# A change to a kernel

A Trainium2 kernel in raw Bass. Each change is traced through the code before it is run; then its result is given, and at the end why.

## The inputs

From the reference program:

~~~python
kernel_name = 'mk_adaln_ffn_d2_seqx_r8_7a10b1'
~~~

The reference program's inputs, by name, type and shape:

~~~text
x: float32 [128, 32, 128]
cond_8: float32 [128, 8]
L0_cond_W_base: float32 [128, 128]
L0_cond_b_base: float32 [128]
L0_cond_As: float32 [8, 16, 128]
L0_cond_Bs: float32 [8, 128, 16]
L0_ffn_weight: float32 [128, 128]
L0_ffn_gamma: float32 [128]
L0_ffn_beta: float32 [128]
L1_cond_skill_gate: float32 [8, 128, 512]
L1_cond_skill_up: float32 [8, 128, 512]
L1_cond_skill_down: float32 [8, 512, 128]
L1_cond_shared_gate: float32 [128, 512]
L1_cond_shared_up: float32 [128, 512]
L1_cond_shared_down: float32 [512, 128]
L1_ffn_w_gate: float32 [384, 128]
L1_ffn_w_up: float32 [384, 128]
L1_ffn_w_down: float32 [128, 384]
~~~

## The kernel

This version passes the check below. Parts that the changes do not touch are left out, as marked.

~~~python
from contextlib import ExitStack
import concourse.bass as bass
from concourse import mybir
F32 = mybir.dt.float32
F32R = mybir.dt.float32r
BF16 = mybir.dt.bfloat16
I32 = mybir.dt.int32
I16 = mybir.dt.int16
U16 = mybir.dt.uint16
U32 = mybir.dt.uint32
ALU = mybir.AluOpType
ACT = mybir.ActivationFunctionType
X = mybir.AxisListType.X
XY = mybir.AxisListType.XY
ADD, SUB, MUL = ALU.add, ALU.subtract, ALU.mult
T = 32
E = 8
PT = 16
NT = 30
WIDE = 6
NARROW = 14
NM = WIDE + NARROW
NSLOT = PT * NT
XR = 4
DW = 136
RM = 12582912.0
J0 = 2
WRING = 5
class Waits:
    def __init__(self, e):
        self.e, self.passed = e, {}
    def wait_ge(self, sem, n):
        if n > self.passed.get(sem.name, 0):
            self.e.wait_ge(sem, n)
            self.passed[sem.name] = n
def program(nc, x, cond, Wb, bb, As, Bs, fw, gamma, beta, sg, su, sd, hg, hu, hd, wg, wu, wd, out):
    ctx = ExitStack()
    with ctx:
        base = 16512
        off = [base]
        def at(name, shape, dt, o=None):
            n = 2 if dt in (BF16, I16, U16) else 4
            for d in shape[1:]:
                n *= d
            n = (n + 31) // 32 * 32
            if o is None:
                o = off[0]
                off[0] += n
            assert o + n <= 229344, (name, o + n)
            return nc.alloc_sbuf_tensor_at(name, shape, dt, offset=o)
        def sem(name):
            return ctx.enter_context(nc.semaphore(name))
        ps = ctx.enter_context(nc.psum_tensor("ps", [128, 4096], F32))
        bank = [ps[:, 512 * i:512 * i + 512] for i in range(8)]
        X1 = at("X1", [128, T, 128], F32)
        WT = at("WT", [128, 2, 2, 512], F32R, base)
        identF = at("identF", [128, 128], F32)
        WQ = at("WQ", [128, 9, 128], F32)
        S = at("S", [128, 192], F32)
# ... lines 60 to 64 left out
        WD = at("WD", [128, 2, E * 512], F32R)
        Wr = at("Wr", [128, 3, 2, 2, 512], F32R)
        RX = off[0]
        XT = at("XT", [128, 2, T, 128], F32R)
        C = at("C", [128, T * DW], F32)
        RH = off[0]
# ... lines 71 to 74 left out
        RQ = off[0]
# ... lines 76 to 78 left out
        RS = off[0]
        SHh = [at(f"SHh{m}", [128, 512], F32R) for m in range(2)]
        SHl = [at(f"SHl{m}", [128, 512], F32R) for m in range(2)]
        SD = at("SD", [128, 2, 512], F32R)
# ... lines 83 to 98 left out
        stg = at("stg", [128, 8, 512], F32)
# ... lines 100 to 119 left out
        ST = at("ST", [128, 2, 8], F32)
        KC = at("KC", [128, 8], F32)
        assert off[0] <= RH, off[0] - RH
        off[0] = RH
        wst = at("wst", [128, WRING, 2, 512], F32R)
        WbTh = at("WbTh", [128, 128], F32R)
        WbTl = at("WbTl", [128, 128], F32R)
        AsTh = at("AsTh", [128, 128], F32R)
        AsTl = at("AsTl", [128, 128], F32R)
        BT = at("BT", [128, 128], F32)
        w2T = at("w2T", [128, 128], F32)
        grow = at("grow", [1, 3, 128], F32)
        KS = at("KS", [128, 4, 2, 12], F32)
        RT = at("RT", [128, 8, 8], F32)
# ... lines 134 to 145 left out
        U = at("U", [128, 3, 4096], F32, R1 + 49152)
        G = at("G", [128, 3, 4096], F32, RH)
        tS = at("tS", [128, 4, 1024], F32, R1)
        U_i = at("U_i", [128, 3, 4096], I16, R1)
        UA = at("UA", [128, 12, 1024], I16, R1 + 16384)
# ... lines 151 to 154 left out
        xscr = nc.dram_tensor("xscr", (128, T * 128), F32, kind="Internal").ap()
        wscr = nc.dram_tensor("wscr", (E * 128, 2048), F32, kind="Internal").ap()
        s_cond, s_as, s_wb, s_bs = sem("s_cond"), sem("s_as"), sem("s_wb"), sem("s_bs")
        s_x = [sem(f"s_x{i}") for i in range(5)]
        s_rows, s_fw, s_wq = sem("s_rows"), sem("s_fw"), sem("s_wq")
        s_stg = [sem(f"s_stg{i}") for i in range(8)]
        s_wst = [sem(f"s_wst{i}") for i in range(WRING)]
        s_wr = [sem(f"s_wr{i}") for i in range(3)]
        s_wz, d_ov = sem("s_wz"), sem("d_ov")
        s_xs = [sem(f"s_xs{i}") for i in range(2)]
        s_xr, s_ob, s_zero = sem("s_xr"), sem("s_ob"), sem("s_zero")
        k_const, d_const = sem("k_const"), sem("d_const")
        p_xt, p_wt, p_rows, p_hid, p_z, p_var, p_rst, p_route, p_w2 = (
            sem(n) for n in ("p_xt", "p_wt", "p_rows", "p_hid", "p_z", "p_var", "p_rst", "p_route", "p_w2"))
        a_exp, a_xh, a_wt, a_rows, a_sq, a_zg, a_beta, a_whi = (
            sem(n) for n in ("a_exp", "a_xh", "a_wt", "a_rows", "a_sq", "a_zg", "a_beta", "a_whi"))
        d_xl, d_wt, d_rows, d_hid, d_var, d_xn, d_mx1 = (
            sem(n) for n in ("d_xl", "d_wt", "d_rows", "d_hid", "d_var", "d_xn", "d_mx1"))
        d_rt, d_w2, d_hot, d_absw, d_place, d_parts, d_tern, d_ord, d_et = (
            sem(n) for n in ("d_rt", "d_w2", "d_hot", "d_absw", "d_place", "d_parts", "d_tern", "d_ord", "d_et"))
        k_tab, d_tab, p_tab = sem("k_tab"), sem("d_tab"), sem("p_tab")
        k_wlo, k_rst = sem("k_wlo"), sem("k_rst")
        d_col, p_max, d_top = sem("d_col"), sem("p_max"), sem("d_top")
        d_sc = sem("d_sc")
        a_q, d_q, p_q, d_x1, p_x1t, a_xt, d_xt = (
            sem(n) for n in ("a_q", "d_q", "p_q", "d_x1", "p_x1t", "a_xt", "d_xt"))
        a_wdh, k_wdl, a_wt2 = sem("a_wdh"), sem("k_wdl"), sem("a_wt2")
        p_sg, p_su, a_sg, d_sh, a_shh, d_shl, k_shl, p_sd, a_sy, d_sy = (
# ... lines 183 to 195 left out
        QSC, XSC, XIV, XPQ = 1, 2, 3, 4
        GSC, GIV, GIX, GPQ, GPR, USC, UIV, UIX = range(5, 13)
        YSC, YIV, YIX, OUS, OUR, OSC, ORC, OIX = range(13, 21)
        RMC, ONE = S4[:, 36:37], S4[0:1, 40:41]
        A0, A1, AZ, AV, AR = (bank[0], bank[1]), bank[2], bank[3], bank[4], (bank[5], bank[7])
        BG, BU, BY, BX = (bank[0], bank[1]), (bank[2], bank[3]), (bank[4], bank[5]), (bank[6], bank[7])
        NG, NR, HK = 2 * E, 2 * E + 3, 4 * J0
        IOTA, PART, TRI0, IDENT, TRI, CTR, HALVES, MEAN, NONE, PLACES = 3, 4, 5, 6, 7, 8, 9, 10, 11, 12
        SPLITS = (0, 2, 2, 2, 2, 2, 2, 2, 2, 3, 0, 0)
        LARGEST = {10: 0, 12: 1, 14: 2, 18: 3, 22: 4, 26: 5, 30: 6, 33: 7}
        WDS = {8: (0,), 10: (1, 2), 11: (3, 4)}
        WTURN = (20, 22, 24)
        SPAN = {"": slice(0, 512), "a": slice(0, 256), "b": slice(256, 512)}
        def stored(k):
            return 16 * len(range(k, NG, WRING))
        WHY = "made from the slots' rows alone"
        def on_pool(m):
            return m < 4 or (HK <= m <= 29 and m % 2 == 0)
        def low_at(m):
            return (k_shl if on_pool(m) else d_shl), sum(on_pool(x) == on_pool(m) for x in range(m + 1))
        def c_there(j):
            return (a_ci, j + 1) if j < 3 else (k_ci, j - 2)
        def c_low_there(j):
            return (k_xcl, j // 2 - 1) if j in (5, 7) else (d_xcl, (1, 2, 3, 4, 5, 0, 6)[j])
        def cols(j):
            return slice(512 * j, 512 * j + 512)
        def wide_c(A):
            return A.rearrange("p (t b) -> p t b", t=4)
        def group(j):
            return C[:, 4 * DW * j:4 * DW * (j + 1)].rearrange("p (t b) -> p t b", t=4)[:, :, 0:128]
        def spot(r):
            return C[:, bass.ds(r, T, step=DW)]
        def place(n):
            return (n if n < HK else n + 2) % 4
        def half(q, h):
            return slice(256 * (q % 2) + 128 * h, 256 * (q % 2) + 128 * h + 128)
        TILES = [16, 17, 0, 18, 19, 1, 20, 21, 2, 22, 23, 3, 24, 25, 4, 26, 27, 5, 28, 29]
        def size(i):
            return 16 if TILES[i] < 16 else 12
        def pair(s):
            return s % 2
        def rows(A, s, b=0):
            return A[:, 2 * b:2 * b + 2, 0:T * size(s // 2)]
        def x_half(a, j):
            return XT[:, a, 4 * j:4 * j + 4, :].rearrange("p t b -> p (t b)")
        SX, IX, SU, IU, SG_, IG, SGQ, S2, I2, S3, I3, SXQ, SGR, TMP, MXC, MXG, MXU, MX2, MX3, RC = range(44, 64)
        GM, UM, G2M, OM = 66, 78, 90, 104
        def col(k):
            return S[:, k:k + 1]
        def slot(s):
            return ps[:, 1024 * s:1024 * s + 1024]
        def sloti(s):
            return slot(s).bitcast(I32)
        def pc(p):
            return slice(1024 * p, 1024 * p + 1024)
        HALF = {"": slice(0, 1024), "a": slice(0, 512), "b": slice(512, 1024)}
        ORDER = [(q, jp) for jp in range(4) for q in range(3)]
        PIECE = [4 * q + jp for q, jp in ORDER]
        POOLED = (3, 6, 9)
# ... lines 255 to 257 left out
        PE_ORDER = "u0 u1 gt gsp u2 u3 u4 u5 u6 u7 u8 u9 u10 u11 ut usp".split()
        ACT_ORDER = ("e0 e1 q0 e2 s0 e3 e4 q1 e5 s1 q2 e6 s2 e7 s3 e8 q4 e9 s4 e10 q5 e11 s5 q7 s6 q8 s7 q10 s8 A4 s9 A7 "
                     "s10 q11 A2 s11a A10 s11b A5 A1 A9 A8 A3 A6 A0 Q0 Q1 Q2 Q3 Q4 Q5 Q6 Q7 Q8 Q9 Q10 A11 Q11").split()
        DVE_ORDER = ("gtop gsc r0 r1 r2 r3 y0 m0 r5 r4 y1 r6 m1 y2 r8 r7 r9 y4 r10 r11 um y5 utop m2 usc m4 y7 m3 m5 y8 m7 "
                     "m6 m8 y10 m10 y11b y11a m9 m11a m11b").split()
        POOL_ORDER = "q6 t0 q3 t1 t2 q9 t3 t4 y3 t5 t6 t7 y6 t8 t9 t10 y9 t11a t11b v0 v1 v2 v3 v4 v5 v6 v7 v8 v9 v10 v11".split()
        OF = {0: 2, 1: 3, 2: 2, 4: 3, 5: 2, 7: 1, 8: 3, 10: 2, 11: 0}
        def nth(order, step):
            return sum(k[0] == step[0] and k[1:2].isdigit() for k in order[:order.index(step) + 1])
        def pooled_nth(step):
            return sum(k[0] == step[0] and int(k[1:]) in POOLED for k in POOL_ORDER[:POOL_ORDER.index(step) + 1] if k[1:].isdigit())
        def part(j, a_, b_):
            return ps[:, 1536 * (j % 2):1536 * (j % 2) + 1536].bitcast(I32).rearrange("p (q n) -> p q n", q=3)[:, :, 128 * a_:128 * b_]
        PARTS = [(0, 1, 2, 3, 4), (0, 2, 4)] + 6 * [(0, 4)]
        OPARTS = [sum(len(x) - 1 for x in PARTS[:j + 1]) for j in range(8)]
        def o_part(j, t):
            return (OPARTS[j - 1] if j else 0) + sum(x <= t for x in PARTS[j][:-1])
        def home(j, t):
            return bank[0 if (j, t // 2) == (7, 1) else 6 + j % 2]
        block = ctx.enter_context(nc.Block())
        @block.tensor
        def _(e):
            w = Waits(e)
            def turn(o_, i_):
                return e.transpose(o_, i_, identF[:, :])
            def mm(o_, l, r, start=True, stop=True):
                return e.matmul(o_, l, r, start=start, stop=stop, skip_group_check=True)
            def busy(k, B, w_, x_):
                for _ in range(k):
                    mm(B, w_, x_)
            def turn_max(k, B, src):
                w.wait_ge(d_col, k + 1)
                turn(B[0:1, 0:128], src).then_inc(p_max, 1)
            def spread_max(k, B):
                w.wait_ge(d_top, k + 1)
                mm(B[:, 128:129], ONE.broadcast_to([1, 128]), S4[0:1, 41 + k:42 + k]).then_inc(p_max, 1)
# ... lines 294 to 297 left out
            turn(bank[6][:, 384:512], w2r[:, :]).then_inc(p_w2, 1)
            def hidden(i):
                b = i % 3
                w.wait_ge(a_xh, i + 1)
                w.wait_ge(d_wt, 1)
                if i >= 1:
                    w.wait_ge(d_hid, i)
                mm(A1, AsTh[:, :], xTh[:, b, :], True, False)
                mm(A1, AsTl[:, :], xTh[:, b, :], False, False)
                w.wait_ge(d_xl, i + 1)
                mm(A1, AsTh[:, :], xTl[:, b, :], False, True).then_inc(p_hid, 1)
            def turns(i):
                w.wait_ge(s_x[0 if i == 0 else (i + 2) // 2], 16)
                if i >= 2:
                    w.wait_ge(d_xl, i - 1)
                for t in range(4):
                    last = turn(A0[i % 2][:, 128 * t:128 * t + 128], X1[:, 4 * i + t, :])
                last.then_inc(p_xt, 1)
            for n in range(12):
# ... lines 317 to 331 left out
                if n == 2:
                    hidden(1)
                    w.wait_ge(s_bs, 16)
                    mm(AV[:, 0:128], bsr[:, :], ctr[:, :]).then_inc(p_rows, 1)
                    w.wait_ge(d_rows, 2)
                    w.wait_ge(a_wt, 2)
# ... lines 338 to 355 left out
                if n == 1:
                    w.wait_ge(d_hot, 1)
                    w.wait_ge(k_const, TRI)
                    mm(bank[6][:, 0:8], tri[:, :], S[:, 64:72])
                    mm(bank[6][:, 8:16], ones[:, :], S[:, 64:72]).then_inc(p_route, 1)
                if n == 4:
                    w.wait_ge(d_absw, 1)
                    mm(bank[6][:, 16:17], ones[:, :], S[:, 10:11]).then_inc(p_route, 1)
                if n == 6:
                    w.wait_ge(d_place, 2)
                    mm(bank[6][0:1, 0:NSLOT], bcF[:, :], Pm[:, :]).then_inc(p_route, 1)
                if n == 8:
                    w.wait_ge(d_parts, 2)
                    w.wait_ge(d_ord, 1)
                    mm(bank[6][:, 18:20], ones[:, :], S[:, 46:48])
                    turn(bank[6][:, 384:512], tpos[:, :]).then_inc(p_route, 1)
                if n > 2 and n - 1 < 8:
                    hidden(n - 1)
                i = n - 2
                if 0 <= i < 8:
# ... lines 376 to 378 left out
                    if i >= 1:
                        w.wait_ge(d_var, i)
                    for t in range(4):
                        last = mm(AV[:, t:t + 1], sq[:, i % 2, 128 * t:128 * t + 128], KC[:, 4:5])
                    last.then_inc(p_var, 1)
                i = n - 3
                if 0 <= i < 8:
                    w.wait_ge(k_rst, i + 1)
                    w.wait_ge(d_rows, 3)
                    if i >= 2:
                        w.wait_ge(d_xn, i - 1)
                    for t in range(4):
                        B = A0[1] if i == 7 and t >= 2 else AR[i % 2]
# ... lines 392 to 400 left out
            w.wait_ge(d_tab, 1)
            w.wait_ge(d_var, 8)
            mm(bank[4][0:1, 0:NSLOT], ones[:, 0:1], tmpQ[:, :]).then_inc(p_tab, 1)
            w.wait_ge(k_tab, 3)
            mm(bank[3][:, 0:NSLOT], ones[:, :], tmpP[:, :], True, False)
            mm(bank[3][:, 0:NSLOT], ones[:, :], iof[:, :], False, True).then_inc(p_tab, 1)
            def shared_up(n):
                j, q, b = n // 4, n % 4, n % 2
                ws = slice(128 * q, 128 * q + 128)
                w.wait_ge(d_xt, j + 1)
                w.wait_ge(k_wlo, NR)
                if n >= 2:
                    w.wait_ge(a_sg, n - 1)
# ... lines 414 to 423 left out
            def shared_down(m):
                j, q = m // 4, m % 4
                k = 0 if j < J0 else j % 2
                ws = slice(128 * q, 128 * q + 128)
                w.wait_ge(*low_at(m))
                if q == 0 and j == 1:
                    w.wait_ge(a_sy, 1)
                if q == 0 and j >= 4:
                    w.wait_ge(d_sy, j - 3)
                mm(BY[k], SD[:, 0, ws], Hh[:, m % 4, :], q == 0, False)
                mm(BY[k], SD[:, 1, ws], Hh[:, m % 4, :], False, False)
                mm(BY[k], SD[:, 0, ws], Hl[:, m % 4, :], False, q == 3).then_inc(p_sd, 1)
# ... lines 436 to 472 left out
            def down(s):
                i, h = divmod(s, 2)
                n = T * size(i)
                Z = BY[i % 2][:, 0:n]
# ... lines 477 to 614 left out
        def _(e):
            w = Waits(e)
            def cp(o_, i_):
                return e.tensor_copy(o_, i_)
            def tt(o_, a, b, op):
                return e.tensor_tensor(o_, a, b, op)
            def ts(o_, a, s1, s2, op0, op1=ALU.bypass):
                return e.tensor_scalar(o_, a, s1, s2, op0, op1)
            def stt(o_, a, s, b, op0, op1):
                return e.scalar_tensor_tensor(out=o_, in0=a, scalar=s, in1=b, op0=op0, op1=op1)
            def red(o_, i_, op, absv=False):
                return e.tensor_reduce(o_, i_, X, op, apply_absolute_value=absv)
            def low(o_, a, hi):
                return tt(o_, a, hi.bitcast(F32), SUB)
            def top(k, B):
                w.wait_ge(p_max, 2 * k + 1)
                red(S4[0:1, 41 + k:42 + k], B[0:1, 0:128], ALU.max).then_inc(d_top, 1)
            routed = 0
            def step(ins):
                nonlocal routed
                ins.then_inc(d_rt, 1)
                routed += 1
                return routed
# ... lines 638 to 641 left out
            ts(w2r[:, :].rearrange("b (e r) -> b e r", e=E),
               S[:, 0:8].rearrange("b (e a) -> b e a", a=1).broadcast_to([128, E, 16]), 2.0, None, MUL).then_inc(d_w2, 1)
            w.wait_ge(p_w2, 1)
            cp(w2T[:, :], bank[6][:, 384:512]).then_inc(d_w2, 1)
# ... lines 646 to 653 left out
            def narrow(i):
                b = i % 3
                w.wait_ge(a_xh, i + 1)
                if i >= 3:
                    w.wait_ge(p_z, i - 2)
                low(xTl[:, b, :], A0[i % 2], xTh[:, b, :]).then_inc(d_xl, 1)
            def hidden(i):
                w.wait_ge(p_hid, i + 1)
                w.wait_ge(d_w2, 2)
                if i >= 2:
                    w.wait_ge(p_z, i - 1)
                tt(hs[:, i % 2, :].rearrange("p (t b) -> p t b", t=4), A1.rearrange("p (t b) -> p t b", t=4),
                   w2T[:, :].rearrange("p (a b) -> p a b", a=1).broadcast_to([128, 4, 128]), MUL).then_inc(d_hid, 1)
            for n in range(12):
                if n < 8:
                    narrow(n)
                if n == 0:
# ... lines 671 to 684 left out
                    w.wait_ge(d_rt, n_)
                    n_ = step(ts(S[:, 36:38], S[:, 34:36], 1.0 - 1.0 / 12, None, MUL))
                    w.wait_ge(d_rt, n_hot)
                    tt(S[:, 64:72], S[:, 48:56], S[:, 56:64], ADD).then_inc(d_hot, 1)
                    w.wait_ge(d_rt, n_)
                    step(stt(S[:, 38:40], S[:, 34:36], 1.0 / 12, S[:, 36:38], MUL, ADD))
                if n == 1:
                    w.wait_ge(a_wt, 2)
                    low(WbTl[:, :], bank[5][:, 0:128], WbTh[:, :]).then_inc(d_wt, 1)
                    hidden(0)
                    w.wait_ge(p_rows, 1)
                    cp(S[:, 8:10], AZ[:, 0:2]).then_inc(d_rows, 1)
                    cp(S[:, 143:144], AZ[:, 2:3]).then_inc(d_rows, 1)
                if n == 2:
                    hidden(1)
                    w.wait_ge(a_rows, 2)
                    w.wait_ge(d_rows, 1)
                    tt(KC[:, 6:7], KC[:, 5:6], S[:, 8:9], MUL).then_inc(d_rows, 1)
                    w.wait_ge(p_route, 1)
                    step(cp(S[:, 72:80], bank[6][:, 0:8]))
                    n_all = step(cp(S[:, 80:88], bank[6][:, 8:16]))
# ... lines 706 to 716 left out
                if n == 3:
# ... lines 718 to 721 left out
                    n_a = step(tt(KS[:, 0, 0, 4:12], S[:, 88:96], KS[:, 0, 1, 4:12], SUB))
                    hidden(2)
                    n_ = n_a
                    for k in range(3):
# ... lines 726 to 728 left out
                KA, KB = KS[:, 3, 0, 4:12], KS[:, 3, 1, 4:12]
                def after(*counts):
                    w.wait_ge(d_rt, max(counts))
                if n == 4:
# ... lines 733 to 735 left out
                    n_3 = step(tt(RT[:, 2, :], KB, KS[:, 0, 1, 4:12], SUB))
                    hidden(3)
                    n_4 = step(tt(etC[:, 0:16, :], iof[0:1, 0:16].rearrange("p (t a) -> p t a", a=1).broadcast_to([1, 16, 7]),
                                  KS[0:1, 3, 0, 4:11].rearrange("p (a e) -> p a e", a=1).broadcast_to([1, 16, 7]), ALU.is_ge))
                    n_5 = step(ts(iot[:, 0:NT], iof[0:1, 0:NT], -1.0, float(NT - 1), MUL, ADD))
                    n_6 = step(stt(etF[:, NT:NT + 1], KS[0:1, 3, 0, 11:12], float(NARROW - WIDE), KS[0:1, 3, 1, 11:12], ADD, ALU.max))
                    n_7 = step(ts(etB[:, WIDE:16], iof[0:1, WIDE:16], KS[0:1, 3, 0, 11:12], None, ALU.is_lt))
                    after(n_4)
                    n_4 = step(red(etA[:, 0:16], etC[:, 0:16, :], ADD))
                if n in (5, 6, 7, 8):
                    if n == 5:
                        w.wait_ge(k_const, PART)
                        cp(bcF[:, :], bcI[:, :]).then_inc(d_place, 1)
                        w.wait_ge(d_rt, n_tmp)
                        stt(Pm[:, :], iof[:, :], S[:, 43:44], tmpP[:, :], ALU.is_equal, ADD).then_inc(d_place, 1)
                        w.wait_ge(p_route, 2)
                        n_ = step(ts(S[:, 44:45], bank[6][:, 16:17], 0.7 / 16384, None, MUL))
                    if n == 6:
                        w.wait_ge(d_rt, n_)
                        n_7 = step(tt(tsc[:, :], tpos[:, :], tneg[:, :], ADD))
                        step(tt(tpos[:, :], tpos[:, :], tneg[:, :], SUB))
                        w.wait_ge(d_rt, n_7)
                        red(S[:, 46:47], tsc[:, :], ADD).then_inc(d_parts, 1)
                    if n == 7:
                        w.wait_ge(p_route, 3)
                        cp(ordI[:, :], bank[6][0:1, 0:NSLOT]).then_inc(d_ord, 1)
                    hidden(n - 1)
                if n == 9:
                    w.wait_ge(p_route, 4)
                    n_ = step(ts(S[:, 140:141], bank[6][:, 18:19], 1.0, None, ALU.max))
                    cp(tern[:, :], bank[6][:, 384:512]).then_inc(d_tern, 1)
                    w.wait_ge(d_rt, n_)
                    n_ = step(e.reciprocal(S[:, 141:142], S[:, 140:141]))
                i = n - 4
                if 0 <= i < 8:
                    for h in "ab" if i == 7 else ("",):
                        w.wait_ge(a_beta, i + 1 + (h == "b"))
                        m = 183 if h == "b" else 184 + i
                        red(S[:, m:m + 1], xnT[:, cols(i)][:, SPAN[h]], ALU.max, True).then_inc(d_mx1, 1)
                if n == 4:
                    after(n_1, n_2, n_3)
                    n_1 = step(ts(RT[:, 3, :], RT[:, 0, :], 12.0, -28.0, ALU.is_ge, MUL))
                    n_2 = step(ts(RT[:, 4, :], RT[:, 0, :], 24.0, -28.0, ALU.is_ge, MUL))
                    n_3 = step(tt(RT[:, 5, :], KA, RT[:, 2, :], ADD))
                    n_8 = step(stt(RT[:, 6, :], RT[:, 1, :], 16.0, S[:, 72:80], MUL, ADD))
                    after(n_1, n_2)
# ... lines 782 to 808 left out
                if n == 5:
                    w.wait_ge(d_rt, n_)
                    n_6 = step(ts(S[:, 45:46], S[:, 44:45], -1.0, None, MUL))
                    step(ts(tpos[:, :], fwr[:, :], S[:, 44:45], None, ALU.is_gt))
                    w.wait_ge(d_rt, n_6)
                    n_ = step(ts(tneg[:, :], fwr[:, :], S[:, 45:46], None, ALU.is_lt))
                if n == 6:
                    w.wait_ge(d_parts, 1)
                    n_ = step(tt(tsc[:, :], tpos[:, :], fwr[:, :], MUL))
                    w.wait_ge(d_rt, n_)
                    red(S[:, 47:48], tsc[:, :], ADD).then_inc(d_parts, 1)
                if n == 9:
                    w.wait_ge(d_rt, n_)
                    n_alpha = step(tt(S[:, 142:143], S[:, 141:142], bank[6][:, 19:20], MUL))
                i = n - 2
                if 0 <= i < 8:
                    w.wait_ge(p_var, i + 1)
                    if i >= 2:
                        w.wait_ge(k_rst, i - 1)
                    ts(ST[:, i % 2, 0:4], AV[:, 0:4], 1.0, 1e-5, MUL, ADD).then_inc(d_var, 1)
                i = n - 3
                if 0 <= i < 8:
                    for h in "ab" if i == 7 else ("",):
                        w.wait_ge(p_rst, i + 1 + (h == "b"))
                        w.wait_ge(a_zg, i + 1)
                        tt(xnT[:, cols(i)][:, SPAN[h]], (A0[1] if h == "b" else AR[i % 2])[:, SPAN[h]], xnT[:, cols(i)][:, SPAN[h]], MUL).then_inc(d_xn, 1)
                if n == 4:
                    after(n_tmp)
                    n_tmp = step(ts(tmpP[:, :], iof[:, :], S[:, 42:43], None, ALU.is_equal))
                    after(n_et)
                    step(ts(etI[:, 0, 0:NT + 1], etF[:, 0:NT + 1], 512.0, None, MUL))
                    ts(etI[:, 1, 0:NT], etF[:, 0:NT], 128.0, None, MUL).then_inc(d_et, 1)
            w.wait_ge(d_mx1, 9)
            red(S[:, 180:181], S[:, 183:192], ALU.max).then_inc(d_col, 1)
# ... lines 843 to 851 left out
            def shared_hidden(n):
                w.wait_ge(p_su, n + 1)
                w.wait_ge(a_sg, n + 1)
                if 4 <= n < HK:
                    w.wait_ge(*low_at(n - 4))
                if n >= HK + 4:
                    w.wait_ge(*low_at(n - 4))
                tt(HbS[:, place(n), :], Gb[:, n % 2, :], BU[n % 2], MUL).then_inc(d_sh, 1)
            def shared_low(m):
                w.wait_ge(a_shh, m + 1)
                low(Hl[:, m % 4, :], HbS[:, place(m), :], Hh[:, m % 4, :]).then_inc(d_shl, 1)
            for j in range(12):
                if j < 8:
                    w.wait_ge(a_q, j + 1)
                    ts(qT[:, cols(j)], xnT[:, cols(j)], RM, None, SUB).then_inc(d_q, 1)
                if 1 <= j < 9:
                    xj = X1w[:, cols(j - 1)]
# ... lines 869 to 881 left out
                if 0 <= n < HK:
                    if n == 0:
                        for k in range(WRING):
                            w.wait_ge(s_wst[k], stored(k))
                    shared_hidden(n)
                if 1 <= n <= HK and not on_pool(n - 1):
# ... lines 888 to 890 left out
            def hidden_of(s):
                w.wait_ge(p_eu, s + 1)
                if s:
                    w.wait_ge(d_ehl, s)
                w.wait_ge(a_eg, s + 1)
                tt(rows(HbS, s), rows(Gb, s), ps[:, 1024:2048].rearrange("p (u n) -> p u n", u=2)[:, :, 0:T * size(s // 2)], MUL).then_inc(d_eh, 1)
            def low_of(s):
                w.wait_ge(a_ehh, s + 1)
                low(rows(Hl, s, pair(s)), rows(HbS, s), rows(Hh, s, pair(s))).then_inc(d_ehl, 1)
            def places(i, h):
                n = size(i) - 8 if h else 8
                t = PT * TILES[i] + 8 * h
                w.wait_ge(d_tab, 3)
                return nc.values_load_multi_w_load_instructions(
                    colI[0:1, t:t + n], engines=(mybir.EngineType.DVE,), min_val=0, max_val=DW - 1, skip_runtime_bounds_check_because=WHY)[1]
            def scatter(i, h, at_):
                n = size(i) // 2
                t = PT * TILES[i] + n * h
                w.wait_ge(p_ed, 2 * i + 2)
                w.wait_ge(s_zero, 16)
                w.wait_ge(a_sy, J0)
                if i or h:
                    w.wait_ge(d_ey, 2 * i + h)
                for s in range(n):
                    c = spot(at_[n * h + s])
                    last = stt(c, BY[i % 2][:, T * (n * h + s):T * (n * h + s) + T], Wt[:, t + s:t + s + 1], c, MUL, ADD)
                last.then_inc(d_ey, 1)
            Sb = S4[:, 0:36]
            w9 = WQ[:, :, :].rearrange("p k (q i) -> p (k q) i", i=32)
            def wide(c):
                return c.rearrange("p (q a) -> p q a", a=1).broadcast_to([128, 36, 32])
# ... lines 922 to 1015 left out
            e.reciprocal(col(IX), col(SX)).then_inc(d_sc, 1)
            ts(col(SXQ), col(SX), 1.0 / 32767, None, MUL).then_inc(d_sc, 1)
            def c_low(j):
                w.wait_ge(*c_there(j))
                w.wait_ge(k_xch, j + 1)
                low(XCl[:, cols(j)], C_i[:, cols(j)], XCh[:, cols(j)]).then_inc(d_xcl, 1)
            def largest(k, D, m, there):
                p = PIECE[k]
                w.wait_ge(there, k + 1)
                return red(S[:, m + p:m + p + 1], D[:, pc(p)], ALU.max, True)
            def scale(sc, iv, mx, k):
                w.wait_ge(d_sc, XPQ)
                ts(col(sc), mx, col(SXQ), 1e-12, MUL, ALU.max).then_inc(d_sc, 1)
                w.wait_ge(d_sc, k)
                e.reciprocal(col(iv), col(sc)).then_inc(d_sc, 1)
                w.wait_ge(d_sc, k + 1)
                tt(col(iv), col(iv), col(SX), MUL).then_inc(d_sc, 1)
# ... lines 1033 to 1045 left out
            for step_ in DVE_ORDER:
# ... lines 1047 to 1049 left out
                elif step_ == "gsc":
                    w.wait_ge(p_max, 6)
                    scale(SG_, IG, bank[7][:, 128:129], GSC)
                    ts(col(SGQ), col(SG_), 1.0 / 65536, None, MUL).then_inc(d_sc, 1)
                    w.wait_ge(d_sc, GPQ)
                    ts(col(SGR), col(SGQ), 1.0 / 32767, None, MUL).then_inc(d_sc, 1)
                elif step_ == "um":
                    w.wait_ge(d_mxu, 12)
# ... lines 1058 to 1091 left out
            w.wait_ge(d_sc, OUS)
            ts(col(SGR), col(I3), 1.0 / 32767, None, MUL).then_inc(d_sc, 1)
            for p in range(12):
                w.wait_ge(a_yq, p + 1)
# ... lines 1096 to 1128 left out
        def _(e):
            w = Waits(e)
            def do(o_, i_, func=ACT.Copy, **kw):
                return e.activation(o_, i_, func, **kw)
            e.dma_start(S[:, 0:8], cond).then_inc(s_cond, 16)
            e.dma_start(asr[:, :], As.rearrange("e r c -> (e r) c")).then_inc(s_as, 16)
            e.dma_start(wbr[:, :], Wb).then_inc(s_wb, 16)
            e.dma_start(bsr[:, :].rearrange("o (e r) -> o e r", e=E), Bs.rearrange("e o r -> o e r")).then_inc(s_bs, 16)
            w.wait_ge(d_const, 2)
            do(S[0:1, 15:16], ONE, ACT.Exp)
            w.wait_ge(d_rt, 1)
            do(S[:, 16:24], S[:, 0:8], ACT.Exp, bias=S[:, 12:13], scale=1.0, accum_out=S[:, 13:14]).then_inc(a_exp, 1)
            split = 0
            def down_high(k):
                w.wait_ge(s_stg[k], 64 if k < 3 else 48)
                do(WD[:, 0, cols(k)], wdr[:, k, :]).then_inc(a_wdh, 1)
            for n in range(12):
                if n < 8:
                    w.wait_ge(p_xt, n + 1)
                    if n >= 3:
                        w.wait_ge(p_z, n - 2)
# ... lines 1150 to 1161 left out
                if n == 2:
                    w.wait_ge(p_rows, 2)
                    do(BT[:, :], AV[:, 0:128]).then_inc(a_rows, 1)
                    w.wait_ge(p_rows, 3)
                    do(KC[:, 5:6], AR[0][:, 128:129]).then_inc(a_rows, 1)
                i = n - 2
                if 0 <= i < 8:
                    w.wait_ge(p_z, i + 1)
                    if i >= 2:
                        w.wait_ge(p_var, i - 1)
                    w.wait_ge(a_rows, 2)
                    do(sq[:, i % 2, :], AZ, ACT.Square, bias=KC[:, 5:6]).then_inc(a_sq, 1)
                    w.wait_ge(d_rows, 3)
                    do(xnT[:, cols(i)], AZ, ACT.Identity, scale=S[:, 8:9], bias=KC[:, 6:7]).then_inc(a_zg, 1)
                for _ in range(SPLITS[n]):
                    b = split % 8
                    w.wait_ge(s_stg[b], 16 * (split // 8 + 1))
                    if WRING <= split < NG:
                        w.wait_ge(s_wst[split % WRING], 16 * (split // WRING))
                    hi = wst[:, split % WRING, 0, :] if split < NG else SHh[split - NG][:, :] if split < NR - 1 else SD[:, 0, :]
                    do(hi, stg[:, b, :]).then_inc(a_whi, 1)
                    split += 1
                for k in WDS.get(n, ()):
                    down_high(k)
            do(S[:, 11:12], S[:, 13:14], ACT.Gelu_apprx_tanh)
            def shared_gelu(n):
                w.wait_ge(p_sg, n + 1)
                if n >= 2:
                    w.wait_ge(d_sh, n - 1)
                do(Gb[:, n % 2, :], BG[n % 2], ACT.Gelu_apprx_tanh).then_inc(a_sg, 1)
            def shared_high(m):
                w.wait_ge(d_sh, m + 1)
                if 4 <= m < HK or m >= HK + 4:
                    w.wait_ge(p_sd, m - 3)
                do(Hh[:, m % 4, :], HbS[:, place(m), :]).then_inc(a_shh, 1)
            def shared_sum(m):
                w.wait_ge(p_sd, m + 1)
                w.wait_ge(s_zero, 16)
                do(group(m // 4), wide_c(BY[0])).then_inc(a_sy, 1)
            def round_xn(j):
                w.wait_ge(d_sc, QSC)
                do(xnT[:, cols(j)], xnT[:, cols(j)], ACT.Identity, scale=S[:, 183:184], bias=RMC).then_inc(a_q, 1)
            round_xn(0)
            round_xn(1)
            for j in range(12):
                if j < 6:
                    round_xn(j + 2)
                if 1 <= j < 9:
                    i = j - 1
                    w.wait_ge(p_x1t, i + 1)
                    w.wait_ge(k_wlo, NR)
                    do(x_half(0, i), bank[5 + i % 3]).then_inc(a_xt, 1)
                    if 3 <= i < 6:
                        down_high(2 + i)
                n = j - 2
                if n == 0:
                    for k in range(WRING):
                        w.wait_ge(s_wst[k], stored(k))
                if 0 <= n < HK:
                    shared_gelu(n)
# ... lines 1222 to 1227 left out
            def gelu_of(s):
                w.wait_ge(p_eg, s + 1)
                w.wait_ge(*((d_eh, s) if s else (d_sh, HK)))
                do(rows(Gb, s), ps[:, 0:1024].rearrange("p (u n) -> p u n", u=2)[:, :, 0:T * size(s // 2)], ACT.Gelu_apprx_tanh).then_inc(a_eg, 1)
            def high_of(s):
                w.wait_ge(d_eh, s + 1)
                w.wait_ge(*((p_ed, s - 1) if s >= 2 else (p_sd, 2 * s + 6)))
                do(rows(Hh, s, pair(s)), rows(HbS, s)).then_inc(a_ehh, 1)
            def down_weights(i):
                at_ = nc.values_load_multi_w_load_instructions(
                    etI[0:1, 0, TILES[i]:TILES[i] + 1], engines=(mybir.EngineType.Activation,), min_val=0, max_val=7 * 512,
                    skip_runtime_bounds_check_because=WHY)[1][0]
                if i < 2:
                    w.wait_ge(p_x1t, 4 * i + 4)
                    w.wait_ge(s_xs[i], 64)
                    w.wait_ge(a_wdh, E)
                    w.wait_ge(k_wdl, E)
                else:
                    w.wait_ge(p_ed, 2 * i - 2)
                do(WT[:, i % 2, :, :], WD[:, :, bass.ds(at_, 512)]).then_inc(a_wt2, 1)
# ... lines 1248 to 1338 left out
        def _(e):
            w = Waits(e)
            def ts(o_, a, s1, s2, op0=MUL, op1=ADD):
                return e.tensor_scalar(o_, a, s1, s2, op0, op1)
            def low(o_, a, hi):
                return e.tensor_tensor(o_, a, hi.bitcast(F32), SUB)
            e.memset(identF[:, :], 0.0).then_inc(k_const, 1)
            e.memset(ones[:, :], 1.0).then_inc(k_const, 1)
# ... lines 1347 to 1359 left out
            e.iota(vint[:, :], pattern=[[0, 2 * NT + 1], [1, 8]], base=128, channel_multiplier=0).then_inc(k_const, 1)
            split = 0
            for n in range(12):
                i = n - 2
                if 0 <= i < 8:
                    w.wait_ge(d_var, i + 1)
                    w.wait_ge(k_const, HALVES)
                    if i >= 2:
                        w.wait_ge(p_rst, i - 1)
                    e.tensor_tensor(ST[:, i % 2, 4:8], ST[:, i % 2, 0:4], KC[:, 0:4], ALU.pow).then_inc(k_rst, 1)
                if n == 9:
                    w.wait_ge(k_const, PLACES)
# ... lines 1372 to 1374 left out
                    w.wait_ge(d_et, 1)
                    w.wait_ge(k_tab, 2)
                    ts(iof[:, :], iof[:, :], S[:, 43:44], S[:, 39:40], ALU.is_equal, MUL).then_inc(k_tab, 1)
                for _ in range(SPLITS[n]):
                    hi, lo = ((wst[:, split % WRING, 0, :], wst[:, split % WRING, 1, :]) if split < NG else
                              (SHh[split - NG][:, :], SHl[split - NG][:, :]) if split < NR - 1 else (SD[:, 0, :], SD[:, 1, :]))
                    w.wait_ge(a_whi, split + 1)
                    low(lo, stg[:, split % 8, :], hi).then_inc(k_wlo, 1)
                    split += 1
            def down_low(k):
                w.wait_ge(a_wdh, k + 1)
                low(WD[:, 1, cols(k)], wdr[:, k, :], WD[:, 0, cols(k)]).then_inc(k_wdl, 1)
            w.wait_ge(d_tab, 3)
            w.wait_ge(p_tab, 2)
            e.memset(C[:, 0:8 * DW], 0.0).then_inc(k_zero, 1)
            def shared_low(m):
                w.wait_ge(a_shh, m + 1)
                low(Hl[:, m % 4, :], HbS[:, place(m), :], Hh[:, m % 4, :]).then_inc(k_shl, 1)
# ... lines 1393 to 1433 left out
            for n_, step in enumerate(POOL_ORDER):
                kind, h = step[0], step[-1] if step[-1] in "ab" else ""
                p = int(step[1:].rstrip("ab"))
                c = HALF[h]
                k = POOLED.index(p) if p in POOLED else None
                if kind == "q":
                    w.wait_ge(d_sc, GIX)
# ... lines 1441 to 1468 left out
        def _(e):
            w = Waits(e)
            def input_part(k):
                a_, b_ = ((0, 4), (4, 8), (8, 16), (16, 24), (24, 32))[k]
                e.dma_start(X1[:, a_:b_, :], x[:, a_:b_, :]).then_inc(s_x[k], 16)
# ... lines 1474 to 1477 left out
            def staged(n):
                if n < NG:
                    e.dma_start(stg[:, n % 8, :], (sg, su)[n % 2][n // 2]).then_inc(s_stg[n % 8], 16)
                elif n < NR - 1:
                    e.dma_start(stg[:, n % 8, :], (hg, hu)[n - NG]).then_inc(s_stg[n % 8], 16)
                else:
                    e.dma_start(stg[:, n % 8, :].rearrange("p (c h) -> p c h", c=4),
                                hd.rearrange("(c p) h -> p c h", p=128)).then_inc(s_stg[n % 8], 16)
            e.dma_start(fwr[:, :], fw).then_inc(s_fw, 16)
            w.wait_ge(s_bs, 16)
# ... lines 1488 to 1491 left out
            for n in range(NR):
                w.wait_ge(k_wlo, n + 1)
                if n < NG:
                    e.dma_start(wscr[128 * (n // 2):128 * (n // 2) + 128, 1024 * (n % 2):1024 * (n % 2) + 1024],
                                wst[:, n % WRING, :, :].bitcast(F32).rearrange("p a h -> p (a h)")).then_inc(s_wst[n % WRING], 16)
                if n + 8 < NR:
                    staged(n + 8)
                for k in {11: (0,), 12: (1,), 13: (2,), 14: (3,), 15: (4, 5, 6, 7)}.get(n, ()):
                    e.dma_start(wdr[:, k, :].rearrange("p (c h) -> p c h", c=4),
                                sd[k].rearrange("(c p) h -> p c h", p=128)).then_inc(s_stg[k], 16)
                if n == 9:
                    e.dma_start(WQ[:, 0:3, :], wu.rearrange("(k p) h -> p k h", p=128)).then_inc(s_wq, 16)
                    e.dma_start(WQ[:, 3:6, :], wg.rearrange("(k p) h -> p k h", p=128)).then_inc(s_wq, 16)
                    e.dma_start(WQ[:, 6:9, :], wd.rearrange("p (k i) -> p k i", k=3)).then_inc(s_wq, 16)
            def load_tile(i, done):
                w.wait_ge(d_et, 1)
                row = e.value_load(etI[0:1, 1, TILES[i]:TILES[i] + 1], min_val=0, max_val=7 * 128)
                for k in range(WRING):
                    w.wait_ge(s_wst[k], stored(k))
                if i in (0, 1):
                    w.wait_ge(k_wdl, 4 * i + 4)
                if i >= 3:
                    w.wait_ge(p_eu, 2 * i - 4)
                e.dma_start(Wr[:, i % 3, :, :, :].bitcast(F32).rearrange("p m a h -> p (m a h)"),
                            wscr[bass.ds(row, 128), :]).then_inc(done, 16)
# ... lines 1517 to 1545 left out
_INS = ['x', 'cond_8', 'L0_cond_W_base', 'L0_cond_b_base', 'L0_cond_As', 'L0_cond_Bs', 'L0_ffn_weight', 'L0_ffn_gamma',
        'L0_ffn_beta', 'L1_cond_skill_gate', 'L1_cond_skill_up', 'L1_cond_skill_down', 'L1_cond_shared_gate',
        'L1_cond_shared_up', 'L1_cond_shared_down', 'L1_ffn_w_gate', 'L1_ffn_w_up', 'L1_ffn_w_down']
def kernel(**inputs):
# ... lines 1550 to 1555 left out
    for name in _INS:
        a = _np.ascontiguousarray(inputs[name])
        arrays[f"in_{name}_dram"] = a
        args.append(nc.dram_tensor(f"in_{name}_dram", a.shape, _mybir.dt.from_np(a.dtype), kind="ExternalInput").ap())
    args.append(nc.dram_tensor("out_0_dram", (128, 32, 128), _mybir.dt.float32, kind="ExternalOutput").ap())
# ... lines 1561 to 1564 left out
~~~

## The check

Each version is built for the chip and then run in the instruction-level simulator with its race detector on. The run must end, and the outputs must be finite and agree with the reference within bounds. A version can fail by a data race, a semaphore race, a deadlock, NaN or inf, wrong values, a read of memory that it has not written, or a refusal by the build. The simulator fills memory that was never written with NaN and refuses most reads of bytes that still belong to an earlier tile.

## Change 1, to the kernel above

~~~diff
--- before.py
+++ after.py
@@ -173,7 +173,7 @@
         d_rt, d_w2, d_hot, d_absw, d_place, d_parts, d_tern, d_ord, d_et = (
             sem(n) for n in ("d_rt", "d_w2", "d_hot", "d_absw", "d_place", "d_parts", "d_tern", "d_ord", "d_et"))
         k_tab, d_tab, p_tab = sem("k_tab"), sem("d_tab"), sem("p_tab")
-        k_wlo, k_rst = sem("k_wlo"), sem("k_rst")
+        k_whi, k_wlo, k_rst = sem("k_whi"), sem("k_wlo"), sem("k_rst")
         d_col, p_max, d_top = sem("d_col"), sem("p_max"), sem("d_top")
         d_sc = sem("d_sc")
         a_q, d_q, p_q, d_x1, p_x1t, a_xt, d_xt = (
@@ -201,9 +201,10 @@
         BG, BU, BY, BX = (bank[0], bank[1]), (bank[2], bank[3]), (bank[4], bank[5]), (bank[6], bank[7])
         NG, NR, HK = 2 * E, 2 * E + 3, 4 * J0
         IOTA, PART, TRI0, IDENT, TRI, CTR, HALVES, MEAN, NONE, PLACES = 3, 4, 5, 6, 7, 8, 9, 10, 11, 12
-        SPLITS = (0, 2, 2, 2, 2, 2, 2, 2, 2, 3, 0, 0)
+        SPLITS = (0, 2, 2, 1, 2, 1, 2, 1, 2, 2, 2, 2)
+        NP = sum(SPLITS[:9])
         LARGEST = {10: 0, 12: 1, 14: 2, 18: 3, 22: 4, 26: 5, 30: 6, 33: 7}
-        WDS = {8: (0,), 10: (1, 2), 11: (3, 4)}
+        WDS = {1: (2,), 2: (3,), 3: (4, 5), 4: (6,), 5: (7,)}
         WTURN = (20, 22, 24)
         SPAN = {"": slice(0, 512), "a": slice(0, 256), "b": slice(256, 512)}
         def stored(k):
@@ -744,12 +745,13 @@
                     n_4 = step(red(etA[:, 0:16], etC[:, 0:16, :], ADD))
                 if n in (5, 6, 7, 8):
                     if n == 5:
+                        hidden(4)
+                        w.wait_ge(p_route, 2)
+                        n_ = step(ts(S[:, 44:45], bank[6][:, 16:17], 0.7 / 16384, None, MUL))
                         w.wait_ge(k_const, PART)
                         cp(bcF[:, :], bcI[:, :]).then_inc(d_place, 1)
                         w.wait_ge(d_rt, n_tmp)
                         stt(Pm[:, :], iof[:, :], S[:, 43:44], tmpP[:, :], ALU.is_equal, ADD).then_inc(d_place, 1)
-                        w.wait_ge(p_route, 2)
-                        n_ = step(ts(S[:, 44:45], bank[6][:, 16:17], 0.7 / 16384, None, MUL))
                     if n == 6:
                         w.wait_ge(d_rt, n_)
                         n_7 = step(tt(tsc[:, :], tpos[:, :], tneg[:, :], ADD))
@@ -759,7 +761,8 @@
                     if n == 7:
                         w.wait_ge(p_route, 3)
                         cp(ordI[:, :], bank[6][0:1, 0:NSLOT]).then_inc(d_ord, 1)
-                    hidden(n - 1)
+                    if n > 5:
+                        hidden(n - 1)
                 if n == 9:
                     w.wait_ge(p_route, 4)
                     n_ = step(ts(S[:, 140:141], bank[6][:, 18:19], 1.0, None, ALU.max))
@@ -772,6 +775,12 @@
                         w.wait_ge(a_beta, i + 1 + (h == "b"))
                         m = 183 if h == "b" else 184 + i
                         red(S[:, m:m + 1], xnT[:, cols(i)][:, SPAN[h]], ALU.max, True).then_inc(d_mx1, 1)
+                i = n - 2
+                if 0 <= i < 8:
+                    w.wait_ge(p_var, i + 1)
+                    if i >= 2:
+                        w.wait_ge(k_rst, i - 1)
+                    ts(ST[:, i % 2, 0:4], AV[:, 0:4], 1.0, 1e-5, MUL, ADD).then_inc(d_var, 1)
                 if n == 4:
                     after(n_1, n_2, n_3)
                     n_1 = step(ts(RT[:, 3, :], RT[:, 0, :], 12.0, -28.0, ALU.is_ge, MUL))
@@ -820,12 +829,6 @@
                 if n == 9:
                     w.wait_ge(d_rt, n_)
                     n_alpha = step(tt(S[:, 142:143], S[:, 141:142], bank[6][:, 19:20], MUL))
-                i = n - 2
-                if 0 <= i < 8:
-                    w.wait_ge(p_var, i + 1)
-                    if i >= 2:
-                        w.wait_ge(k_rst, i - 1)
-                    ts(ST[:, i % 2, 0:4], AV[:, 0:4], 1.0, 1e-5, MUL, ADD).then_inc(d_var, 1)
                 i = n - 3
                 if 0 <= i < 8:
                     for h in "ab" if i == 7 else ("",):
@@ -1138,7 +1141,7 @@
             do(S[0:1, 15:16], ONE, ACT.Exp)
             w.wait_ge(d_rt, 1)
             do(S[:, 16:24], S[:, 0:8], ACT.Exp, bias=S[:, 12:13], scale=1.0, accum_out=S[:, 13:14]).then_inc(a_exp, 1)
-            split = 0
+            split = NP
             def down_high(k):
                 w.wait_ge(s_stg[k], 64 if k < 3 else 48)
                 do(WD[:, 0, cols(k)], wdr[:, k, :]).then_inc(a_wdh, 1)
@@ -1173,7 +1176,7 @@
                     do(sq[:, i % 2, :], AZ, ACT.Square, bias=KC[:, 5:6]).then_inc(a_sq, 1)
                     w.wait_ge(d_rows, 3)
                     do(xnT[:, cols(i)], AZ, ACT.Identity, scale=S[:, 8:9], bias=KC[:, 6:7]).then_inc(a_zg, 1)
-                for _ in range(SPLITS[n]):
+                for _ in range(SPLITS[n] if n >= 9 else 0):
                     b = split % 8
                     w.wait_ge(s_stg[b], 16 * (split // 8 + 1))
                     if WRING <= split < NG:
@@ -1181,9 +1184,9 @@
                     hi = wst[:, split % WRING, 0, :] if split < NG else SHh[split - NG][:, :] if split < NR - 1 else SD[:, 0, :]
                     do(hi, stg[:, b, :]).then_inc(a_whi, 1)
                     split += 1
-                for k in WDS.get(n, ()):
-                    down_high(k)
             do(S[:, 11:12], S[:, 13:14], ACT.Gelu_apprx_tanh)
+            for k in range(2):
+                down_high(k)
             def shared_gelu(n):
                 w.wait_ge(p_sg, n + 1)
                 if n >= 2:
@@ -1211,8 +1214,8 @@
                     w.wait_ge(p_x1t, i + 1)
                     w.wait_ge(k_wlo, NR)
                     do(x_half(0, i), bank[5 + i % 3]).then_inc(a_xt, 1)
-                    if 3 <= i < 6:
-                        down_high(2 + i)
+                    for k in WDS.get(i, ()):
+                        down_high(k)
                 n = j - 2
                 if n == 0:
                     for k in range(WRING):
@@ -1378,7 +1381,14 @@
                 for _ in range(SPLITS[n]):
                     hi, lo = ((wst[:, split % WRING, 0, :], wst[:, split % WRING, 1, :]) if split < NG else
                               (SHh[split - NG][:, :], SHl[split - NG][:, :]) if split < NR - 1 else (SD[:, 0, :], SD[:, 1, :]))
-                    w.wait_ge(a_whi, split + 1)
+                    if split < NP:
+                        w.wait_ge(s_stg[split % 8], 16 * (split // 8 + 1))
+                        if split >= WRING:
+                            w.wait_ge(s_wst[split % WRING], 16 * (split // WRING))
+                        e.tensor_copy(hi, stg[:, split % 8, :]).then_inc(k_whi, 1)
+                        w.wait_ge(k_whi, split + 1)
+                    else:
+                        w.wait_ge(a_whi, split + 1 - NP)
                     low(lo, stg[:, split % 8, :], hi).then_inc(k_wlo, 1)
                     split += 1
             def down_low(k):
~~~

### Trace

1. The hunks in diff order.
 - `k_whi` is a new semaphore.
 - `SPLITS` is respread, `NP = sum(SPLITS[:9])` is new, and `WDS` is keyed by the ACT x1 step `i`.
 - DVE at n=5 runs `hidden(4)` and the S44 threshold before the `bcF`/`Pm` writes.
 - `hidden(n - 1)` becomes conditional on n > 5.
 - The DVE `d_var` block (AV, `ST`) moves ahead of the routing arithmetic, and the old copy is removed.
 - ACT starts `split` at NP and splits only for n >= 9.
 - ACT `down_high(0)` and `(1)` move after the loop, and 2, 3 and 4 move into the x1 loop.
 - Pool makes the high halves itself for split < NP, with its own `s_stg`/`s_wst` waits, into `wst`.

2. Split counts. SPLITS[:9] is 0+2+2+1+2+1+2+1+2 = 13, so NP = 13. The tail 2+2+2 gives 19 = `NR`. Pool runs 0..12 in n=1..8 and 13..18 in n=9..11. ACT runs `split` 13..18 in the same n=9..11. `a_whi` reaches 6. Pool waits `split + 1 - NP`: 1 at split 13, 3 at 15, 6 at 18. `k_wlo` still ends at 19, so `w.wait_ge(k_wlo, NR)` is met.

3. Is stg data present before Pool reads it? Split 0 waits `s_stg[0]` 16, split 7 waits `s_stg[7]` 16, split 8 waits `s_stg[0]` 32, and split 12 waits `s_stg[4]` 32. `staged(8)` is issued after `k_wlo` 1, which follows Pool's wait for 16. `staged(16)` needs `k_wlo` 9, after Pool's wait for 32. No later increment can fill an earlier Pool wait.

4. Can the wst ring be overwritten early? Split 5 waits `s_wst[0]` 16 (store 0), split 10 waits `s_wst[0]` 32 (stores 0, 5), and split 12 waits `s_wst[2]` 32. These precede both the copy and `low`, so both halves are covered. ACT split 13 waits `s_wst[3]` 32 (stores 3, 8), which orders it behind Pool's split 8. Split 15 waits `s_wst[0]` 48. Splits 16 to 18 use `SHh` and `SD`, which no earlier split writes.

5. Pool writes hi and then reads it. `e.tensor_copy(hi, ...).then_inc(k_whi, 1)` is followed by `w.wait_ge(k_whi, split + 1)`, with values 1..13 and one increment each. The Trainium skill's GPSIMD page says that consecutive Pool instructions do not synchronise the cores; this wait supplies the completion. SP stores after `k_wlo`, which follows that wait, so the hi half is complete too. Operands are SBUF, F32 in and F32R out, and Pool's `low` already writes F32R. No PSUM is involved.

6. stg reuse: `staged(n + 8)` follows `k_wlo` n+1. For split < 13 both readers are Pool and both are ordered. For split >= 13 the ACT read ends at `a_whi`, which Pool awaits before `low`.

7. `s_stg[0]` also counts `wdr[0]`, issued after `k_wlo` 12, while ACT split 16 waits for 48. Could wdr[0]'s increments supply part of 48 while `staged(16)` is in flight? The Trainium skill's DMA page says two DMAs on one semaphore can do that. `staged(16)` follows `k_wlo` 9 and `wdr[0]` follows `k_wlo` 12. The printed lines give no completion wait between them. The diff alters neither issue condition nor target; it only delays `k_wlo` 12 from Pool n=6 to n=8, and split 16 from ACT n=9 to n=10. The hazard is not introduced here, and the base version met the same check with it; a small doubt remains since timing changes. Splits 17 and 18 have the same pattern with wdr[1] and wdr[2].

8. Was ACT progress implied by `k_wlo` needed elsewhere? SP loads `WQ` after `k_wlo` 10 and `wdr[0]` after 12. Pool reaches these in n=6 and n=8, after waiting `d_var` 5 and 7. `d_var` follows `p_var`, a matmul that reads ACT's `sq`. An ordering through ACT therefore remains. What aliases those buffers is in left-out lines.

9. Does the new split path deadlock? Pool n <= 8 waits only on DMA, itself and `d_var`. ACT n=9 needs `staged(13)` (`k_wlo` 6), `staged(14)` (7), then 15 (8), 16 (9), 17 (10) and 18 (11), all within Pool's 13. Pool's `k_rst` 8 at n=9 precedes its wait on ACT. No cycle.

10. DVE `d_var` moved forward: could PE need a later DVE line to issue `p_var`? At n=4, PE waits `d_absw` 1 before `hidden(3)`. DVE's own `hidden(3)`, earlier than the moved block, waits `p_hid` 4, so `d_absw` must already precede it. The same argument covers every PE wait ahead of `hidden(n-1)`. PE then waits `d_var` i, from DVE's preceding trip. At n=2, `d_rows` 3 is issued by `tt(KC[:, 6:7], ...)` before the block. At n=9, PE n=8's `d_parts` 2 and `d_ord` 1 come from DVE n=6 and n=7.

11. Data of the moved block: the waits `p_var` i+1 and `k_rst` i-1 move with it. `ST` slot i%2 at i=2 waits `k_rst` 1; at i=7 it waits `k_rst` 6. PE's next AV write still waits `d_var`. The block uses no `step`, so the `n_` values are unchanged. All eight i run once, and the removed copy is the same text.

12. DVE n=5: `hidden(4)` waits `p_hid` 5, from PE n=5. PE first asks for `d_place` 2 at n=6, so no cycle. `p_route` 2 comes from PE n=4. `n_` holds the S44 step, and `cp`/`stt` do not change it; the later `w.wait_ge(d_rt, n_)` still covers S44. `Pm` still waits `n_tmp`. n=6, 7 and 8 still call hidden 5, 6 and 7.

13. The WD order is 0, 1 after the loop, then i=1: 2, i=2: 3, i=3: 4 and 5, i=4: 6, i=5: 7. That is eight, in order, so Pool's `a_wdh` k+1 means the right column. The `s_stg` waits of 64 for k<3 equal four DMAs, and 48 for others equals three. Is wdr overwritten before a late read? `load_tile` waits `k_wdl` 4 for tile 0 and 8 for tile 1, and `down_weights` waits `a_wdh` and `k_wdl` E.

14. Could later highs 2, 3 and 4 form a cycle with Pool? k=5, 6 and 7 keep their place. Highs 2 to 4 now need `p_x1t` 2..4 and the gelus 0 and 1. DVE's printed waits on Pool's shared lows start with `shared_hidden(4)`. Pool's `down_low` call sites are left out, so this closes only for the printed lines.

15. Weighing: no certain fault appears. The riskiest new access is Pool's `tensor_copy` into `wst`, closed by `w.wait_ge(s_wst[split % WRING], 16 * (split // WRING))` and the `k_whi` wait. Residual doubt lies in the unseen `down_low` positions, the aliases, and the shared count of step 7. The forecast is a pass.

Verdict before the run: it passes the check (chance of passing: 83 in 100).

### Result

The version failed with a semaphore race.

~~~text
SemaphoreRace: SP (I-8775) increments semaphore 114:s_stg2 from 48 to 64 and is not ordered after Activation (I-5672)'s wait for it >= 48, which can be met by SP (I-8766) (incremented it to 48) and also by this update: on hardware the wait may pass after either.
~~~

## Trying a fix

Step 7 found this and discounted it. ACT's wait for 48 is split 18's; I-8766 is `staged(18)`, and I-8775 is the `wdr[2]` load, issued after `k_wlo` 14. Issuing `wdr[0..2]` after `k_wlo` 17 to 19 orders each behind its split's wait, without new semaphores.

~~~diff
--- before.py
+++ after.py
@@ -1507,5 +1507,5 @@
                 if n + 8 < NR:
                     staged(n + 8)
-                for k in {11: (0,), 12: (1,), 13: (2,), 14: (3,), 15: (4, 5, 6, 7)}.get(n, ()):
+                for k in {14: (3,), 15: (4, 5, 6, 7), 16: (0,), 17: (1,), 18: (2,)}.get(n, ()):
                     e.dma_start(wdr[:, k, :].rearrange("p (c h) -> p c h", c=4),
                                 sd[k].rearrange("(c p) h -> p c h", p=128)).then_inc(s_stg[k], 16)
~~~

Each wait for 48 now precedes its `a_whi`, Pool's `k_wlo` and the load that reaches 64, for all three shared counts. Columns 3 to 7 were already ordered. No wait inside ACT's split loop needs these loads, so no cycle appears there, and every total is unchanged. The left-out `down_low` positions and aliases could still hide a later deadlock or race; that is the main doubt. Chance of passing: 77 in 100.

The patched version passed the check.

The run confirms that the later issue removes the reported race and that the left-out lines allow it; the three moves were not tested apart, and the patched version was not run on a chip. It cures the fault and keeps every line of change 1. It gives up the overlap of the loads of `wdr[0]` to `wdr[2]` with the splits up to 16, 17 and 18. The printed counts show no further place to mend.

## Why change 1 failed

The rule behind the message: where the waiting engine does not already know the count reached, a DMA's increment that a wait did not count must be ordered after the wait, or after the increments that the wait counted. Before the change slot 0 had cover in code, because ACT waited for 64 in trip 8 and `Waits` then dropped split 16's 48. For slots 1 and 2 no such earlier wait on their own semaphores is printed.

On a chip, ACT and Pool could read `stg` before `hd` fully landed, giving a wrong `SD` (not run).

The trace in hindsight. Step 7 reached the pattern, then closed it with "The hazard is not introduced here, and the base version met the same check with it". It took the earlier pass in place of an order after the change, and the run refused slot 2.

Step 7 also missed a removed protection. `WDS = {8: (0,), ...}` put `down_high(0)` ahead of split 16. With that call after the loop this wait for 64 no longer comes first; the message does not name slot 0. The patched version orders slot 0's load behind its split's wait as well. Step 13 checked the totals 64 and 48 but not which loads could meet the earlier waits. Step 15 then ranked the `wst` copy as riskiest, though its waits do close it. The printed counts in steps 2 to 4 recount correctly. Step 9 is wrong that Pool n <= 8 "waits only on DMA, itself and `d_var`": its `k_rst` block also has `w.wait_ge(p_rst, i - 1)`, a wait on PE that the deadlock argument left out; the reported race does not come from it.

To carry over. When a change moves waits on a semaphore shared by several DMAs, or its increments, check for each wait that every increment it does not count is ordered after that wait or after the increments it counts, unless the same engine already knows the count reached, as when it has already waited for a count at least as high by a wait that is itself safe; an earlier pass does not supply that order.
